# A change to a kernel

A Trainium2 kernel in raw Bass. Each change is traced through the code before it is run; then its result is given, and at the end why.

## The inputs

From the reference program:

~~~python
kernel_name = 'mk_xattn_ffn_d1_seqx_r4_4ace4d'
~~~

The reference program's inputs, by name, type and shape:

~~~text
x: float32 [32, 100, 256]
ctx_768: float32 [32, 361, 192]
L0_xattn_ln1_g: float32 [256]
L0_xattn_ln1_b: float32 [256]
L0_xattn_ln2_g: float32 [192]
L0_xattn_ln2_b: float32 [192]
L0_xattn_Wq: float32 [256, 256]
L0_xattn_bq: float32 [256]
L0_xattn_Wk: float32 [192, 256]
L0_xattn_bk: float32 [256]
L0_xattn_Wv: float32 [192, 256]
L0_xattn_bv: float32 [256]
L0_xattn_Wo: float32 [256, 256]
L0_xattn_bo: float32 [256]
L0_ffn_ws1: float32 [256, 256]
L0_ffn_bs1: float32 [256]
L0_ffn_ws2: float32 [256, 256]
L0_ffn_bs2: float32 [256]
L0_ffn_We1: float32 [31, 256, 256]
L0_ffn_Be1: float32 [31, 256]
L0_ffn_We2: float32 [31, 256, 256]
L0_ffn_Be2: float32 [31, 256]
L0_ffn_Wr: float32 [256, 31]
L0_ffn_br: float32 [31]
~~~

## The kernel

This version passes the check below. Parts that the changes do not touch are left out, as marked.

~~~python
import concourse.bass as bass
from concourse import mybir
from contextlib import ExitStack
F32 = mybir.dt.float32
BF16 = mybir.dt.bfloat16
I32 = mybir.dt.int32
U32 = mybir.dt.uint32
ALU = mybir.AluOpType
ACT = mybir.ActivationFunctionType
AX = mybir.AxisListType
P = 128
B, LQ, LK = 32, 100, 361
D1, D2, E = 256, 192, 256
NE, TOP = 31, 3
INTER = 256
# ... lines 16 to 20 left out
TOKENS = B * LQ
TILES = TOKENS // P
S_E = 8
CAP = TOKENS + P
ROUTED_TILES = (TOKENS * TOP - NE) // P + NE
LIST_END = TOKENS + NE * CAP
FULL_FIRST = (TOKENS * TOP - NE * (P - 1) + P - 1) // P
REC = NE + 8
RQ = D2 + 1
# ... lines 30 to 38 stand in the diff
        self.fixed = isinstance(j, int)
    def back(self, k):
        return At(self.j, self.r - k, self.n)
    def count(self, k=0):
        assert self.r + k >= 0
        return self.r + k if self.fixed else self.j * self.n + (self.r + k)
    def has(self, k):
        assert self.fixed or self.r >= k
        return self.r >= k
    def slot(self, m):
        return self.r % m
    def turn(self, m, k=0):
        assert self.r // m + k >= 0
        return self.r // m + k if self.fixed else self.j * (self.n // m) + (self.r // m + k)
def alone(eng):
    eng.nop(nofuse=True)
def walk(eng, step, lo, hi, n, head=0, tail=0):
# ... lines 56 to 59 left out
    with eng.Fori(0, passes) as j:
        for r in range(lo + head, lo + head + n):
            step(At(j, r, n))
    for i in range(lo + head + n * passes, hi):
# ... lines 64 to 70 stand in the diff
def ends(i):
    return LAST.index(i) if i in LAST else None
ALONE = [t for t in range(TILES) if LAST[t] + 5 >= B]
def batch(i):
    return i if 0 <= i < B else None
def ended(i):
# ... lines 77 to 83 stand in the diff
    with stack:
        def sb(name, shape, dt=F32):
            return stack.enter_context(nc.sbuf_tensor(name, shape, dt))
        def ring(n, name, shape, dt=F32):
            return [sb(f"{name}{i}", shape, dt) for i in range(n)]
        def two(name, shape, dt=F32):
# ... lines 90 to 96 stand in the diff
        w2_all = sb("w2_all", [P, NE + 1, 2 * D1])
        tok = sb("tok", [P, 2, TOKENS])
        b1_all = sb("b1_all", [P, NE + 1, 2])
        b2_all = sb("b2_all", [P, 4, D1])
        ident = sb("ident", [P, P])
        ones, tri = sb("ones", [P, P], BF16), sb("tri", [P, P], BF16)
# ... lines 103 to 109 stand in the diff
        bank = [stack.enter_context(nc.psum_tensor(f"bank{i}", [P, 512], F32)) for i in range(8)]
        wqt_s, wo_s, bo_s, wk_aug, wv_aug, rows_s = (
# ... lines 112 to 115 left out
        over = {1: [w1_all[:, EARLY1:NE, :].rearrange("p e n -> p (e n)"), 0],
                2: [w2_all[:, EARLY2:NE, :].rearrange("p e n -> p (e n)"), 0]}
        def lend(which, parts, width):
            area, at = over[which]
            over[which][1] += width
            assert over[which][1] <= area.shape[1], (which, over[which][1])
            return area[0:parts, at:at + width]
        c_sb = [lend(2, P, 3 * D2).rearrange("p (t d) -> p t d", d=D2) for _ in range(SLOTS)]
# ... lines 124 to 130 stand in the diff
        ones_f = w2_all[:, 16, 0:P]
        cols_s = sb("cols_s", [P, 16])
        g1_s, b1_s, bq_s, bk_s, bv_s = (cols_s[:, 2 * k:2 * k + 2] for k in range(5))
# ... lines 134 to 169 stand in the diff
        z1_ps, q_ps = bank[6][:, 0:2 * P], bank[6][:, 2 * P:4 * P]
        attn_ps = bank[7][:, 0:OW]
        down_ps = [bank[0][:, 0:D1], bank[1][:, 0:D1]]
        up_ps = [bank[2][:, 0:2 * P], bank[3][:, 0:2 * P]]
        tile_ps = [bank[4][:, 0:2 * P], bank[5][:, 0:2 * P]]
        last_ps = [bank[k][:, 0:D1] for k in (4, 5, 6, 7, 1, 0)]
        count_ps, table_ps = bank[4][:, 0:NE], bank[5][:, 0:3 * NT]
        query_weights_in, value_weights_in, cols_in, small_in, made, shared_in, expert_in = sems(
            "query_weights_in", "value_weights_in", "cols_in", "small_in", "made", "shared_in", "expert_in")
        router_in, router_ready, fold_t_made, fold_t_ready, router_made, x_dev_made, x_part_made, parts_read = sems(
# ... lines 180 to 187 stand in the diff
            "aug_ready", "folds_made", "fold_q_ready", "qs_ready", "folds_ready", "dve_chain", "ctx_stat6", "x_stat6", "ctx_stats",
# ... lines 189 to 195 left out
        (h_transposed, h_t_copied, logit_sum, top_vals, neg_made, top_idx, idx_float, picks_made, mask_made,
         msum_made, meta_made, rank_made, slot_sum, slot_picks, slots_made, rsum_made, gates_made) = sems(
            "h_transposed", "h_t_copied", "logit_sum", "top_vals", "neg_made", "top_idx", "idx_float",
# ... lines 199 to 237 stand in the diff
            return eng.value_load(table[0:1, col:col + 1, t.r:t.r + 1].rearrange("a b c -> a (b c)"),
                                  min_val=0 if col == 0 else TOKENS, max_val=top)
        def rated_wait(eng, t):
            if t in ALONE:
                eng.wait_ge(resid_rstd, ALONE.index(t) + 1)
            else:
# ... lines 244 to 251 stand in the diff
            def load_ctx(b):
# ... lines 253 to 255 left out
                sp.dma_start(c_sb[b % SLOTS], ctx_t[b].rearrange("p (t d) -> p t d", d=D2)).then_inc(c_in[b % SLOTS], 16)
            def load_x(t):
# ... lines 258 to 264 stand in the diff
            load_ctx(0)
            sp.dma_start(wv_aug[:, :, 0:D2], wvt.rearrange("(c p) e -> p c e", p=P)).then_inc(value_weights_in, 16)
# ... lines 267 to 270 left out
            def step(i):
# ... lines 272 to 274 left out
                    load_x(starts(i + 4))
# ... lines 276 to 285 stand in the diff
                    sp.dma_start(w2_all[:, NE, :], w2[NE]).then_inc(shared_in, 16)
                if 1 <= i <= len(w1_order):
                    e = w1_order[i - 1]
                    sp.dma_start(w1_all[:, e, :], w1[e]).then_inc(expert_in, 16)
                if 1 <= i <= len(w2_order):
                    e = w2_order[i - 1]
                    if e == 10:
# ... lines 293 to 346 stand in the diff
                if t.has(XS):
                    sp.wait_ge(y_made, t.count(S_E + 1 - XS))
                alone(sp)
                first = table_entry(sp, t, 1, LIST_END)
# ... lines 351 to 355 left out
            sp.wait_ge(pads_out, (len(PADS_SP) + 1) * 16)
# ... lines 357 to 373 stand in the diff
            n = [0]
            def const(ins):
                n[0] += 1
                ins.then_inc(made, 1)
                return n[0]
# ... lines 379 to 398 left out
            const(pool.iota(iota_slot[:, :], pattern=[[CAP, NE]], base=TOKENS, channel_multiplier=0,
# ... lines 400 to 431 stand in the diff
                    pool.wait_ge(mask_made, t + 1)
                    if t >= 1:
# ... lines 434 to 439 stand in the diff
                    pool.wait_ge(slots_made, t + 1)
                    pool.wait_ge(meta_made, t + 1)
                    alone(pool)
                    for k in range(TOP):
                        pool.indirect_dma_start(xs, bass.IndirectOffsetOnAxis(ap=slot[s4][:, k:k + 1], axis=0),
                                                h_sb[s4][:, :], None).then_inc(scattered[s4], 16)
            pool.wait_ge(made, MADE)
# ... lines 447 to 467 stand in the diff
        @block.scalar
        def _(act):
            act.dma_start(cols_s[:, :], cols).then_inc(cols_in, 16)
            act.dma_start(rows_s.rearrange("p c n -> p (c n)"), rows.partition_broadcast(P)).then_inc(cols_in, 16)
# ... lines 472 to 486 left out
            def step(i):
# ... lines 488 to 511 left out
                if t is not None:
# ... lines 513 to 515 left out
                    if t >= 2:
                        act.wait_ge(gates_made, t - 1)
                    alone(act)
# ... lines 519 to 525 stand in the diff
                    act.activation(tok[:, 0, of_batch(b)], mix_ps, ACT.Copy)
# ... lines 527 to 546 left out
                if t is not None:
                    act.wait_ge(h_transposed, t + 1)
                    act.activation(tok[:, :, cut(t)], h_ps.rearrange("p (c q) -> p c q", c=2), ACT.Copy).then_inc(h_t_copied, 1)
                x = starts(i + 1)
                if x is not None:
# ... lines 552 to 563 stand in the diff
                if u.has(2):
                    act.wait_ge(down_made, u.count(-1))
                for m in range(2):
                    ins = act.activation(up[s][:, m * P:m * P + P], up_ps[s][:, m * P:m * P + P], ACT.Gelu,
# ... lines 568 to 571 left out
            for i in STEPS:
                if i == B + 1:
# ... lines 574 to 579 stand in the diff
            for u in range(2, S_E):
# ... lines 581 to 590 left out
            def routed(t):
                copy_t(t.back(-1))
                e = bass.ds(table_entry(act, t, 0, NE - 1), 1)
# ... lines 594 to 601 stand in the diff
                gelu_shared(S_E + NT + k)
        @block.vector
        def _(dve):
            def step(i):
# ... lines 606 to 608 left out
                if new is not None:
                    dve.wait_ge(c_in[new % SLOTS], (new // SLOTS + 1) * 16)
                    for k in range(3):
# ... lines 612 to 618 stand in the diff
                    dve.tensor_scalar(x_part[m2][:, :], attn_ps[:, RB:RB + NE], x_dev[:, mixed % 8:mixed % 8 + 1], None,
# ... lines 620 to 635 stand in the diff
                    dve.tensor_reduce(negmax[s][:, :], bank[s][0:LQ, 0:LK], AX.X, ALU.max, negate=True).then_inc(rowmax_made, 1)
# ... lines 637 to 646 stand in the diff
                    alone(dve)
                    dve.max(rec[r2][:, NE:NE + 8], rec[r2][:, 0:NE]).then_inc(top_vals, 1)
# ... lines 649 to 672 stand in the diff
                    dve.tensor_copy(h_sb[r4][:, WHO:WHO + TOP], idx8[r2][:, 0:TOP]).then_inc(idx_float, 1)
                if ranked is not None:
                    k2, k4 = ranked % 2, ranked % SLOTS
# ... lines 676 to 685 stand in the diff
                    dve.tensor_tensor(picks[r2][:, :, :], iota_e[:, :].unsqueeze(1).to_broadcast([P, TOP, NE]),
                                      h_sb[r4][:, WHO:WHO + TOP].unsqueeze(2).to_broadcast([P, TOP, NE]),
                                      ALU.is_equal).then_inc(picks_made, 1)
                if ranked is not None:
                    dve.wait_ge(slot_sum, ranked + 1)
                    dve.tensor_tensor(slotp[k2][:, :, :], picks[k2][:, :, :],
                                      slotf[k2][:, :].unsqueeze(1).to_broadcast([P, TOP, NE]),
# ... lines 693 to 699 stand in the diff
                        dve.wait_ge(msum_made, routed - 1)
                        dve.wait_ge(gates_made, routed - 1)
# ... lines 702 to 710 left out
                if new is not None:
                    n2 = new % 2
                    dve.wait_ge(ctx_stat6, new + 1)
                    if new_x is not None:
# ... lines 715 to 729 stand in the diff
                    dve.scalar_tensor_tensor(gates_all[:, ranked, 0:NE], exps[k2][:, :], rsum[k2][:, 0:1], mask[k2][:, :],
# ... lines 731 to 737 stand in the diff
                ins.then_inc(late_steps, 1)
# ... lines 739 to 825 left out
            late(dve.tensor_scalar(row0[0:1, 1, :], table_ps[0:1, NT:2 * NT], float(P), None, ALU.mult))
# ... lines 827 to 832 stand in the diff
                e = table_entry(dve, n, 0, NE - 1)
                if n.has(2):
                    dve.wait_ge(up_made, n.count(S_E - 1))
                dve.tensor_copy(w1b[n.slot(2)][:, :], w1_all[:, bass.ds(e, 1), :].rearrange("p o n -> p (o n)"))\
                   .then_inc(w1_ready, 1)
            def evac(t):
                s, sx = t.slot(2), t.slot(XS)
# ... lines 840 to 866 stand in the diff
            for t in range(NT - 2):
# ... lines 868 to 889 stand in the diff
                pe.wait_ge(x_norm, t + 1)
# ... lines 891 to 1139 left out
            for k, t in enumerate(late_tiles):
                u = S_E + NT + k
                if k + 1 < len(late_tiles):
                    up_shared(u + 1, late_tiles[k + 1])
# ... lines 1144 to 1150 stand in the diff
    import concourse.bacc as bacc
# ... lines 1152 to 1166 left out
    rows = np.zeros(2 * D1, np.float32)
# ... lines 1168 to 1189 left out
~~~

## The check

Each version is built for the chip and then run in the instruction-level simulator with its race detector on. The run must end, and the outputs must be finite and agree with the reference within bounds. A version can fail by a data race, a semaphore race, a deadlock, NaN or inf, wrong values, a read of memory that it has not written, or a refusal by the build. The simulator fills memory that was never written with NaN and refuses most reads of bytes that still belong to an earlier tile.

## Change 1, to the kernel above

~~~diff
--- before.py
+++ after.py
@@ -30,9 +30,11 @@
 QX = D2C + NE
 RA, RB = D1 + 1, D1 + 1 + NE
 OW = RB + NE
-WHO, EXPS, SUM, TOKEN = D1, D1 + TOP, D1 + 2 * TOP, D1 + 2 * TOP + 1
-ROW = TOKEN + 1
+WHO, EXPS, DST, SUM = D1, D1 + TOP, D1 + 2 * TOP, D1 + 3 * TOP
+ROW = SUM + 1
 SLOTS = 4
+XS = 6
+SPARE = XS * P
 class At:
     def __init__(self, j, r, n):
         self.j, self.r, self.n = j, r, n
@@ -64,7 +66,7 @@
         step(At(0, i, n))
 FIRST = [(P * t) // LQ for t in range(TILES)]
 LAST = [min(B - 1, (P * t + P - 1) // LQ) for t in range(TILES)]
-EARLY1, EARLY2 = 23, 18
+EARLY1, EARLY2 = 24, 18
 GROUPS = [(8, 11), (0, 1), (11, 14), (1, 3), (14, 17), (3, 5), (17, 20), (5, 7), (20, 23), (7, 8), (23, 25)]
 def starts(i):
     return FIRST.index(i) if i in FIRST else None
@@ -77,7 +79,7 @@
     return sum(1 for b in LAST if b <= i)
 def program(nc, x, ctx_t, cols, rows, wqt, wkt, wvt, wo, bo, w1, be1, w2, b2, wr, br, out):
     xs = nc.dram_tensor("expert_rows_in", [LIST_END + P, ROW], F32, kind="Internal").ap()
-    sums = [nc.dram_tensor(f"sum{k}", [TOKENS + P, D1], F32, kind="Internal").ap() for k in range(3)]
+    routed_rows = nc.dram_tensor("routed_rows", [SPARE + TOP * TOKENS, D1], F32, kind="Internal").ap()
     flat_x = x.rearrange("b t d -> (b t) d")
     flat_out = out.rearrange("b t d -> (b t) d")
     stack = ExitStack()
@@ -90,7 +92,6 @@
             return ring(2, name, shape, dt)
         def sems(*names):
             return [stack.enter_context(nc.semaphore(n)) for n in names]
-        XS = 6
         NT = ROUTED_TILES
         W = XS
         w1_all = sb("w1_all", [P, NE + 1, 2 * INTER])
@@ -103,7 +104,9 @@
         gates_all = sb("gates_all", [P, 28, NE + 1])
         gates_t = sb("gates_t", [P, 7, P])
         iota_slot, iota_e, tile_no = sb("iota_slot", [P, NE]), sb("iota_e", [P, NE]), sb("tile_no", [P, 1])
-        token_no = sb("token_no", [P, TILES])
+        spare_no = sb("spare_no", [P, XS])
+        base = sb("base", [P, TILES, D1])
+        shift = sb("shift", [P, 2, 39])
         pad_row = sb("pad_row", [1, NE], I32)
         pad_rows = sb("pad_rows", [P, ROW])
         msum = two("msum", [P, NE], BF16)
@@ -124,7 +127,12 @@
         z1 = [lend(2, P, D1) for _ in range(2)]
         zt0, zt1 = [lend(2, P, LK) for _ in range(2)], [lend(2, D2C, LK) for _ in range(2)]
         z = [lend(2, P, 3 * (D2 + 1)).rearrange("p (t d) -> p t d", d=D2 + 1) for _ in range(SLOTS)]
-        x_sb = [lend(1, P, D1) for _ in range(8)]
+        rec = [lend(1, P, REC) for _ in range(2)]
+        x_part, logit_part, exps, slotf = ([lend(1, P, NE) for _ in range(2)] for _ in range(4))
+        fold_o0, fold_o1 = lend(1, P, OW), lend(1, QX, OW)
+        assert over[1][1] <= 4 * INTER
+        over[1][1] = 4 * INTER
+        x_sb = [base[:, t, :] for t in range(TILES)]
         probs = [lend(1, LQ, LK) for _ in range(2)]
         probs_t = [lend(1, P, 3 * LQ).rearrange("p (t q) -> p t q", q=LQ) for _ in range(2)]
         z1t = [lend(1, P, 2 * P) for _ in range(2)]
@@ -134,36 +142,43 @@
         g2_0, g2_1, b2_0, b2_1 = cols_s[:, 10:11], cols_s[0:D2C, 11:12], cols_s[:, 12:13], cols_s[0:D2B, 13:14]
         bo_c = cols_s[:, 14:16]
         uq = sb("uq", [P, 2])
-        fold_q = sb("fold_q", [P, 2, RQ + NE])
+        w1b_all = sb("w1b_all", [P, 2, 2 * INTER])
+        fold_q = lend(1, P, 2 * (RQ + NE)).rearrange("p (c n) -> p c n", c=2)
+        first = w1b_all.rearrange("p s n -> p (s n)")
+        stats = first[:, 0:39 * 20].rearrange("p (i k n) -> p i k n", k=5, n=4)
+        dst_no = first[:, 780:855].rearrange("p (t k) -> p t k", k=TOP)
+        c6 = [first[:, 855 + 18 * k:873 + 18 * k].rearrange("p (k n) -> p k n", n=6) for k in range(2)]
+        x6, r6 = ([first[:, 891 + 12 * j + 6 * k:897 + 12 * j + 6 * k] for k in range(2)] for j in range(2))
+        br_s = first[:, 915:915 + NE]
+        wr_s = lend(1, P, 2 * NE).rearrange("p (c e) -> p c e", c=2)
         centred = fold_q[:, :, RQ:RQ + NE]
-        fold_o0, fold_o1 = sb("fold_o0", [P, OW]), sb("fold_o1", [QX, OW])
         fold_t = wqt_s[:, :, 0:RQ]
         qs0, qs1 = sb("qs0", [P, 2]), sb("qs1", [QX, 2])
         x_dev = sb("x_dev", [P, 8])
-        x_part, logit_part = two("x_part", [P, NE]), two("logit_part", [P, NE])
-        wr_s, br_s = sb("wr_s", [P, 2, NE]), sb("br_s", [P, NE])
         mhalf, eps_cols = sb("mhalf", [P, 5]), sb("eps_cols", [P, 5])
-        c6, x6, mv, rs = two("c6", [P, 3, 6]), two("x6", [P, 6]), two("mv", [P, 5, 2]), two("rs", [P, 2, 5])
-        r6 = two("r6", [P, 6])
         negmax, negtop, rinv, rsum = two("negmax", [LQ, 1]), two("negtop", [P, 1]), two("rinv", [P, 1]), two("rsum", [P, 1])
-        rec, idx8, exps = two("rec", [P, REC]), two("idx8", [P, 8], U32), two("exps", [P, NE])
-        picks, mask = two("picks", [P, TOP, NE]), two("mask", [P, NE], BF16)
-        slotf, slotp, slot = two("slotf", [P, NE]), two("slotp", [P, TOP, NE]), ring(SLOTS, "slot", [P, TOP], I32)
+        idx8, mask = two("idx8", [P, 8], U32), two("mask", [P, NE], BF16)
+        spread = gates_t[:, 4:7, :].rearrange("p g q -> p (g q)")[:, 0:4 * TOP * NE].rearrange("p (a k e) -> p a k e", k=TOP, e=NE)
+        picks, slotp = [spread[:, k] for k in range(2)], [spread[:, 2 + k] for k in range(2)]
+        slot = ring(SLOTS, "slot", [P, TOP], I32)
         xt = ring(XS, "xt", [P, ROW])
-        y_sb = ring(XS, "y_sb", [P, D1])
-        h_sb, resid = xt[0:SLOTS], y_sb[0:SLOTS]
-        xtt, up, w1b = two("xtt", [P, 2 * P]), two("up", [P, 2 * P]), two("w1b", [P, 2 * INTER])
+        places = [tok[:, k // 4, D1 * (k % 4):D1 * (k % 4 + 1)] for k in range(8)]
+        y_sb, xtt = places[0:XS], places[XS:8]
+        h_sb = xt[0:SLOTS]
+        up = two("up", [P, 2 * P])
+        w1b = [w1b_all[:, k, :] for k in range(2)]
         cnt_i, cnt_s = sb("cnt_i", [P, 2, NE], I32), sb("cnt_s", [P, 2, NE], I32)
-        ntile, cum, below, unit = (sb(n, [P, 2 * NE]) for n in ("ntile", "cum", "below", "unit"))
-        own_full = sb("own_full", [P, NE])
+        ntile, cum, below, unit = (xt[4][:, 2 * NE * k:2 * NE * (k + 1)] for k in range(4))
+        row0 = xt[5][0:1, 0:2 * NT].rearrange("p (k t) -> p k t", k=2)
+        own_full = xt[5][:, 2 * NT:2 * NT + NE]
         tcol = sb("tcol", [P, 8])
         diag = sb("diag", [P, 3, NT], BF16)
-        table, tile_e = sb("table", [1, 2, NT], I32), sb("tile_e", [P, NT])
-        row0 = sb("row0", [1, 2, NT])
+        table, tile_e = sb("table", [1, 2, NT], I32), gates_all.rearrange("p k e -> p (k e)")[:, 0:NT]
         token = ring(XS, "token", [P, 1], I32)
-        own_exp, gate, inverse = two("own_exp", [P, TOP]), two("gate", [P, 1]), two("inverse", [P, 1])
-        part0, part1 = w1_all[:, 0:TILES, 0:D1], w1_all[:, 0:TILES, D1:2 * D1]
-        part2 = w2_all[:, 0:TILES, 0:D1]
+        own, gate, inverse = two("own", [P, 2, TOP]), two("gate", [P, 2]), two("inverse", [P, 1])
+        FIRST_ROWS = 20
+        rows1 = w1_all[:, 0:30, :].rearrange("p e n -> p (e n)").rearrange("p (t k n) -> p t k n", k=TOP, n=D1)
+        rows2 = w2_all[:, 0:9, :].rearrange("p e n -> p (e n)")[:, 0:6 * TOP * D1].rearrange("p (t k n) -> p t k n", k=TOP, n=D1)
         zt_ps0, zt_ps1 = bank[2], bank[3]
         probs_ps, rank_ps = bank[4][:, 0:3 * LQ], bank[4][:, 320:320 + NE]
         mix_ps, mix2_ps, h_ps = bank[5][:, 0:LQ], bank[7][:, 384:384 + LQ], bank[5][:, 256:256 + 2 * P]
@@ -180,8 +195,6 @@
             "router_in", "router_ready", "fold_t_made", "fold_t_ready", "router_made", "x_dev_made", "x_part_made", "parts_read")
         x_in = sems(*[f"x_in{s}" for s in range(8)])
         c_in = sems(*[f"c_in{s}" for s in range(SLOTS)])
-        h_out = sems(*[f"h_out{s}" for s in range(SLOTS)])
-        base_out = sems(*[f"base_out{s}" for s in range(SLOTS)])
         scattered = sems(*[f"scattered{s}" for s in range(SLOTS)])
         (aug_ready, folds_made, fold_q_ready, qs_ready, folds_ready, dve_chain, ctx_stat6, x_stat6, ctx_stats, ctx_var, ctx_rstd,
          ctx_norm, x_norm) = sems(
@@ -199,39 +212,33 @@
             "picks_made", "mask_made", "msum_made", "meta_made", "rank_made", "slot_sum", "slot_picks", "slots_made",
             "rsum_made", "gates_made")
         (counts_made, late_steps, pads_ready, pads_out, pool_pads_out, diag_made, table_spread, table_made, gates_transposed,
-         gates_t_copied, spare_ready) = sems(
+         gates_t_copied) = sems(
             "counts_made", "late_steps", "pads_ready", "pads_out", "pool_pads_out", "diag_made", "table_spread", "table_made",
-            "gates_transposed", "gates_t_copied", "spare_ready")
+            "gates_transposed", "gates_t_copied")
         tile_in = sems(*[f"tile_in{s}" for s in range(XS)])
-        added = sems("added0", "added1", "added2")
+        put = sems(*[f"put{s}" for s in range(XS)])
+        base_scaled, first_shifts, last_shifts = sems("base_scaled", "first_shifts", "last_shifts")
         (tile_transposed, tile_t_copied, w1_ready, up_made, act_made, down_made, y_made, token_ready, picked,
          inverse_made, gate_made) = sems(
             "tile_transposed", "tile_t_copied", "w1_ready", "up_made", "act_made", "down_made", "y_made", "token_ready",
             "picked", "inverse_made", "gate_made")
         rows_in = sems(*[f"rows_in{g}" for g in range(len(GROUPS))])
-        third_in = sems(*[f"third_in{g}" for g in range(len(GROUPS))])
-        sum_made, final_made, final_out = sems("sum_made", "final_made", "final_out")
-        MADE = 25
+        shared_added, sum_made, final_out = sems("shared_added", "sum_made", "final_out")
+        MADE = 28
         IDENT_MADE = 4
         LATE = 21
         STEPS = range(-2, B + 5)
+        assert len(STEPS) == 39
         w1_order, w2_order = list(range(EARLY1)), list(range(EARLY2))
-        FILL_STEP = 24
-        EXPERT_DMAS = EARLY1 + EARLY2 + 8
+        FILL_STEP, SHIFT_STEP = 24, 20
+        EXPERT_DMAS = EARLY1 + EARLY2 + 5
         PADS_SP, PADS_POOL = range(0, 20), range(20, NE)
-        final_at, n_final = {}, 0
-        for lo, hi in GROUPS:
-            if lo < S_E:
-                n_final += 1
-                for t in range(lo, hi):
-                    final_at[t] = n_final
-            else:
-                for t in range(lo, hi):
-                    n_final += 1
-                    final_at[t] = n_final
         late_tiles = [t for lo, hi in GROUPS if lo >= S_E for t in range(lo, hi)]
         def cut(t):
             return slice(t * P, t * P + P)
+        def rows_at(lo, hi):
+            assert hi <= FIRST_ROWS or lo >= FIRST_ROWS
+            return rows1[:, lo:hi] if hi <= FIRST_ROWS else rows2[:, lo - FIRST_ROWS:hi - FIRST_ROWS]
         def of_batch(b):
             return slice(b * LQ, b * LQ + LQ)
         def table_entry(eng, t, col, top):
@@ -244,8 +251,8 @@
                 eng.wait_ge(ctx_rstd, LAST[t] + 6)
         def pad_start(eng, e):
             return eng.value_load(pad_row[0:1, e:e + 1], min_val=TOKENS, max_val=LIST_END - P)
-        def adds(t, back=0):
-            return t.turn(3, 1 - back // 3) * 16
+        def st(i):
+            return stats[:, i + 2, :, :]
         block = stack.enter_context(nc.Block())
         @block.sync
         def _(sp):
@@ -258,7 +265,7 @@
                 if t >= 8:
                     sp.wait_ge(resid_made, t - 7)
                     alone(sp)
-                sp.dma_start(x_sb[t % 8], flat_x[cut(t), :]).then_inc(x_in[t % 8], 16)
+                sp.dma_start(x_sb[t], flat_x[cut(t), :]).then_inc(x_in[t % 8], 16)
             sp.dma_start(wk_aug[:, :, 0:D2], wkt.rearrange("(c p) e -> p c e", p=P)).then_inc(query_weights_in, 16)
             sp.dma_start(wqt_s[:, :, :], wqt.rearrange("(c p) e -> p c e", p=P)).then_inc(query_weights_in, 16)
             load_x(0)
@@ -276,10 +283,6 @@
                 if i == FILL_STEP:
                     sp.wait_ge(made, MADE)
                     alone(sp)
-                    sp.dma_start(sums[2].rearrange("(k p) n -> p k n", p=P),
-                                 pad_rows[:, 0:D1].unsqueeze(1).to_broadcast([P, TILES + 1, D1])).then_inc(spare_ready, 16)
-                    for k in range(2):
-                        sp.dma_start(sums[k][TOKENS:TOKENS + P, :], pad_rows[:, 0:D1]).then_inc(spare_ready, 16)
                     sp.dma_start(xs[LIST_END:LIST_END + P, :], pad_rows[:, :]).then_inc(pads_out, 16)
                 if i == FILL_STEP + 2:
                     sp.dma_start(w1_all[:, NE, :], w1[NE]).then_inc(shared_in, 16)
@@ -293,54 +296,37 @@
                         sp.wait_ge(folds_ready, 2)
                         alone(sp)
                     sp.dma_start(w2_all[:, e, :], w2[e]).then_inc(expert_in, 16)
-                t = ends(i - 5)
-                if t is not None:
-                    sp.wait_ge(h_made, t + 1)
-                    alone(sp)
-                    sp.dma_start(sums[0][cut(t), :], resid[t % SLOTS][:, :]).then_inc(base_out[t % SLOTS], 16)
-                    sp.dma_start(sums[1][cut(t), :], h_sb[t % SLOTS][:, 0:D1]).then_inc(h_out[t % SLOTS], 16)
             def late1(lo, hi):
                 sp.dma_start(w1_all[:, lo:hi, :], w1[lo:hi].rearrange("e p n -> p e n")).then_inc(expert_in, 16)
             def late2(lo, hi):
                 sp.dma_start(w2_all[:, lo:hi, :], w2[lo:hi].rearrange("e p n -> p e n")).then_inc(expert_in, 16)
             def late_weights(i):
-                if i == B - 3:
-                    sp.wait_ge(resid_made, 20)
-                    alone(sp)
-                    late1(24, 25)
                 if i == B - 1:
                     sp.wait_ge(ctx_norm, B)
                     alone(sp)
                     late2(18, 22)
-                    sp.wait_ge(resid_made, 22)
-                    alone(sp)
-                    late1(25, 26)
                 if i == B + 1:
                     sp.wait_ge(scores_made, B)
                     sp.wait_ge(x_transposed, TILES)
                     alone(sp)
                     late2(22, 26)
-                    sp.wait_ge(resid_made, 24)
-                    alone(sp)
-                    late1(26, 27)
                 if i == B + 2:
                     sp.wait_ge(mix_made, B)
                     sp.wait_ge(q_made, TILES)
                     alone(sp)
                     late2(26, 31)
-                    late1(27, 31)
+                    late1(26, 31)
             for i in STEPS:
                 step(i)
                 late_weights(i)
-            sp.wait_ge(resid_made, TILES)
+            sp.wait_ge(gates_made, TILES)
             alone(sp)
-            late1(23, 24)
+            late1(24, 26)
             def pad(e):
                 sp.dma_start(xs[bass.ds(pad_start(sp, e), P), :], pad_rows[:, :]).then_inc(pads_out, 16)
             sp.wait_ge(pads_ready, 1)
             for s in range(SLOTS):
                 sp.wait_ge(scattered[s], len(range(s, TILES, SLOTS)) * TOP * 16)
-                sp.wait_ge(h_out[s], len(range(s, TILES, SLOTS)) * 16)
             sp.wait_ge(table_made, 1)
             def load(t):
                 s = t.slot(XS)
@@ -357,17 +343,19 @@
             sp.wait_ge(pool_pads_out, len(PADS_POOL) * 16)
             for t in range(FULL_FIRST, NT):
                 load(At(0, t, W))
-            for s in range(3):
-                sp.wait_ge(added[s], len(range(s, NT, 3)) * 16)
-            def rows_of(dram, lo, hi):
-                return dram[lo * P:hi * P, :].rearrange("(k p) n -> p k n", p=P)
+            for s in range(XS):
+                sp.wait_ge(put[s], len(range(s, NT, XS)) * 16)
             for g, (lo, hi) in enumerate(GROUPS):
-                sp.dma_start(part0[:, lo:hi, :], rows_of(sums[0], lo, hi)).then_inc(rows_in[g], 16)
-                sp.dma_start(part1[:, lo:hi, :], rows_of(sums[1], lo, hi)).then_inc(rows_in[g], 16)
-                sp.dma_start(part2[:, lo:hi, :], rows_of(sums[2], lo, hi)).then_inc(third_in[g], 16)
+                rows = routed_rows[SPARE + TOP * lo * P:SPARE + TOP * hi * P, :]
+                sp.dma_start(rows_at(lo, hi).rearrange("p t k n -> p t (k n)"),
+                             rows.rearrange("(t p k) n -> p t (k n)", p=P, k=TOP)).then_inc(rows_in[g], 16)
             for g, (lo, hi) in enumerate(GROUPS):
-                sp.wait_ge(final_made, final_at[hi - 1])
-                sp.dma_start(rows_of(flat_out, lo, hi), part0[:, lo:hi, :]).then_inc(final_out, 16)
+                if lo < S_E:
+                    sp.wait_ge(sum_made, TOP * g + TOP)
+                else:
+                    sp.wait_ge(shared_added, late_tiles.index(hi - 1) + 1)
+                alone(sp)
+                sp.dma_start(flat_out[lo * P:hi * P, :].rearrange("(t p) n -> p t n", p=P), base[:, lo:hi, :]).then_inc(final_out, 16)
             sp.wait_ge(final_out, len(GROUPS) * 16)
         @block.gpsimd
         def _(pool):
@@ -400,32 +388,33 @@
                             allow_small_or_imprecise_dtypes=True))
             const(pool.iota(tile_no[:, :], pattern=[[0, 1]], base=0, channel_multiplier=1,
                             allow_small_or_imprecise_dtypes=True))
-            const(pool.memset(pad_rows[:, 0:SUM], 0.0))
+            const(pool.memset(pad_rows[:, 0:WHO], 0.0))
+            const(pool.memset(pad_rows[:, WHO:EXPS], -1.0))
+            const(pool.memset(pad_rows[:, EXPS:SUM], 0.0))
             const(pool.memset(pad_rows[:, SUM:SUM + 1], 1.0))
-            const(pool.iota(pad_rows[:, TOKEN:TOKEN + 1], pattern=[[0, 1]], base=TOKENS, channel_multiplier=1,
+            const(pool.iota(dst_no.rearrange("p t k -> p (t k)"), pattern=[[TOP * P, TILES], [1, TOP]], base=SPARE, channel_multiplier=TOP,
                             allow_small_or_imprecise_dtypes=True))
-            const(pool.iota(token_no[:, :], pattern=[[P, TILES]], base=0, channel_multiplier=1,
+            const(pool.iota(spare_no[:, :], pattern=[[P, XS]], base=0, channel_multiplier=1,
                             allow_small_or_imprecise_dtypes=True))
+            const(pool.memset(stats[:, :, 4, :], 0.0))
             const(pool.memset(gates_all[:, 0:TILES, NE:NE + 1], 1.0))
             k = const(pool.memset(gates_all[:, TILES:28, :], 0.0))
             assert k == MADE, k
             pool.wait_ge(made, MADE)
             alone(pool)
             def step(i):
-                t, b, s = ends(i - 3), batch(i + 2), i % 2
+                t, b, m = ends(i - 3), batch(i + 2), st(i)
                 n = 4 if t is None else 5
                 if b is not None:
                     pool.wait_ge(ctx_stats, b + 1)
-                    if b >= 2:
-                        pool.wait_ge(x_dev_made, sum(1 for f in FIRST if f <= b - 2))
-                    pool.tensor_tensor(rs[s][:, 0, 0:n], mv[s][:, 0:n, 1], eps_cols[:, 0:n], ALU.add).then_inc(ctx_var, 1)
+                    pool.tensor_tensor(m[:, 0:n, 2], m[:, 0:n, 1], eps_cols[:, 0:n], ALU.add).then_inc(ctx_var, 1)
                     pool.wait_ge(ctx_var, b + 1)
-                    pool.tensor_tensor(rs[s][:, 1, 0:n], rs[s][:, 0, 0:n], mhalf[:, 0:n], ALU.pow).then_inc(ctx_rstd, 1)
+                    pool.tensor_tensor(m[:, 0:n, 3], m[:, 0:n, 2], mhalf[:, 0:n], ALU.pow).then_inc(ctx_rstd, 1)
                 elif t is not None:
                     pool.wait_ge(resid_stats, t + 1)
-                    pool.tensor_tensor(rs[s][:, 0, 4:5], mv[s][:, 4:5, 1], eps_cols[:, 4:5], ALU.add).then_inc(resid_var, 1)
+                    pool.tensor_tensor(m[:, 4:5, 2], m[:, 4:5, 1], eps_cols[:, 4:5], ALU.add).then_inc(resid_var, 1)
                     pool.wait_ge(resid_var, ALONE.index(t) + 1)
-                    pool.tensor_tensor(rs[s][:, 1, 4:5], rs[s][:, 0, 4:5], mhalf[:, 4:5], ALU.pow).then_inc(resid_rstd, 1)
+                    pool.tensor_tensor(m[:, 4:5, 3], m[:, 4:5, 2], mhalf[:, 4:5], ALU.pow).then_inc(resid_rstd, 1)
                 t = ends(i - 4)
                 if t is not None and t < TILES - 1:
                     s = t % 2
@@ -434,6 +423,10 @@
                         pool.wait_ge(rank_made, t)
                         pool.wait_ge(msum_made, t)
                     pool.tensor_tensor(msum[1 - s][:, :], msum[s][:, :], mask[s][:, :], ALU.add).then_inc(msum_made, 1)
+                if i == SHIFT_STEP:
+                    pool.tensor_scalar(shift[:, 0, 0:18], stats[:, 0:18, 4, 3], 1.0, None, ALU.add).then_inc(first_shifts, 1)
+                    pool.scalar_tensor_tensor(shift[:, 1, 0:18], stats[:, 0:18, 4, 0], -1.0, stats[:, 0:18, 4, 3],
+                                              ALU.mult, ALU.mult).then_inc(first_shifts, 1)
                 t = ends(i - 5)
                 if t is not None:
                     s4 = t % SLOTS
@@ -447,21 +440,15 @@
             for i in STEPS:
                 step(i)
             pool.wait_ge(pads_ready, 1)
-            for s in range(SLOTS):
-                pool.wait_ge(base_out[s], len(range(s, TILES, SLOTS)) * 16)
-                pool.wait_ge(h_out[s], len(range(s, TILES, SLOTS)) * 16)
-            pool.wait_ge(spare_ready, 48)
-            def add(t):
-                s, sx = t.slot(3), t.slot(XS)
+            def put_rows(t):
+                sx = t.slot(XS)
                 pool.wait_ge(token_ready, t.count(1))
                 pool.wait_ge(y_made, t.count(S_E + 1))
-                if t.has(3):
-                    pool.wait_ge(added[s], adds(t, 3))
                 alone(pool)
-                pool.indirect_dma_start(sums[s], bass.IndirectOffsetOnAxis(ap=token[sx][:, 0:1], axis=0),
-                                        y_sb[sx][:, :], None, compute_op=ALU.add).then_inc(added[s], 16)
+                pool.indirect_dma_start(routed_rows, bass.IndirectOffsetOnAxis(ap=token[sx][:, 0:1], axis=0),
+                                        y_sb[sx], None).then_inc(put[sx], 16)
             for t in range(NT):
-                add(At(0, t, W))
+                put_rows(At(0, t, W))
                 if t % 3 == 1 and t // 3 < len(PADS_POOL):
                     e = PADS_POOL[t // 3]
                     pool.dma_start(xs[bass.ds(pad_start(pool, e), P), :], pad_rows[:, :]).then_inc(pool_pads_out, 16)
@@ -519,7 +506,7 @@
                     act.activation(exps[s][:, :], rec[s][:, 0:NE], ACT.Exp, bias=negtop[s][:, 0:1],
                                    accum_out=h_sb[s4][:, SUM:SUM + 1])
                     act.activation(h_sb[s4][:, EXPS:EXPS + TOP], rec[s][:, NE:NE + TOP], ACT.Exp, bias=negtop[s][:, 0:1])
-                    act.activation(h_sb[s4][:, TOKEN:TOKEN + 1], token_no[:, t:t + 1], ACT.Copy).then_inc(meta_made, 1)
+                    act.activation(h_sb[s4][:, DST:DST + TOP], dst_no[:, t, :], ACT.Copy).then_inc(meta_made, 1)
                 b = batch(i - 2)
                 if b is not None:
                     act.wait_ge(mix1_made, b + 1)
@@ -552,12 +539,16 @@
                     act.wait_ge(ctx_rstd, i + 2)
                     if x >= 8:
                         act.wait_ge(x_part_made, x - 7)
-                    met = rs[(i + 1) % 2]
-                    act.activation(x_dev[:, x % 8:x % 8 + 1], met[:, 0, 3:4], ACT.Copy, scale=met[:, 1, 3:4]).then_inc(x_dev_made, 1)
+                    met = st(i - 1)
+                    act.activation(x_dev[:, x % 8:x % 8 + 1], met[:, 3, 2:3], ACT.Copy, scale=met[:, 3, 3:4]).then_inc(x_dev_made, 1)
                 t = ends(i - 4)
                 if t is not None:
                     act.wait_ge(top_vals, t + 1)
                     act.activation(negtop[t % 2][:, :], rec[t % 2][:, NE:NE + 1], ACT.Copy, scale=-1.0).then_inc(neg_made, 1)
+            def scale_base(t):
+                i = LAST[t] + 5
+                act.activation(base[:, t, :], base[:, t, :], ACT.Identity, bias=shift[:, 1, i:i + 1],
+                               scale=shift[:, 0, i:i + 1]).then_inc(base_scaled, 1)
             def gelu(u, e):
                 s = u.slot(2)
                 act.wait_ge(up_made, u.count(1))
@@ -574,6 +565,11 @@
                     act.wait_ge(gates_transposed, 4)
                     act.activation(gates_t[:, 0:4, :].rearrange("p g q -> p (g q)"), bank[6][:, :], ACT.Copy).then_inc(gates_t_copied, 1)
                 step(i)
+                if SHIFT_STEP + 2 <= i < SHIFT_STEP + 2 + S_E:
+                    t = i - SHIFT_STEP - 2
+                    act.wait_ge(first_shifts, 2)
+                    act.wait_ge(h_made, t + 1)
+                    scale_base(t)
                 if i == B + 1:
                     gelu_shared(0)
                     gelu_shared(1)
@@ -594,8 +590,12 @@
                 gelu(t.back(-S_E), e)
             act.wait_ge(table_made, 1)
             copy_t(At(0, 0, W))
+            act.wait_ge(last_shifts, 2)
+            act.wait_ge(h_made, TILES)
             for t in range(NT - 1):
                 routed(At(0, t, W))
+                if t % 2 == 1 and S_E + t // 2 < TILES:
+                    scale_base(S_E + t // 2)
             t = At(0, NT - 1, W)
             gelu(t.back(-S_E), bass.ds(table_entry(act, t, 0, NE - 1), 1))
             for k in range(len(late_tiles)):
@@ -612,7 +612,7 @@
                         ins = dve.bn_stats(c6[new % 2][:, k, :], c_sb[new % SLOTS][:, k, :])
                     ins.then_inc(ctx_stat6, 1)
                 if mixed is not None:
-                    m2, m4 = mixed % 2, mixed % SLOTS
+                    m2 = mixed % 2
                     dve.wait_ge(attn_made, mixed + 1)
                     dve.reciprocal(rinv[m2][:, :], attn_ps[:, D1:D1 + 1]).then_inc(rinv_made, 1)
                     dve.wait_ge(x_dev_made, mixed + 1)
@@ -620,16 +620,14 @@
                                       ALU.mult).then_inc(x_part_made, 1)
                 if mixed is not None:
                     dve.wait_ge(rinv_made, mixed + 1)
-                    if mixed >= SLOTS:
-                        dve.wait_ge(base_out[m4], (mixed // SLOTS) * 16)
-                    dve.scalar_tensor_tensor(resid[m4][:, :], attn_ps[:, 0:D1], rinv[m2][:, 0:1], x_sb[mixed % 8], ALU.mult,
+                    dve.scalar_tensor_tensor(base[:, mixed, :], attn_ps[:, 0:D1], rinv[m2][:, 0:1], x_sb[mixed], ALU.mult,
                                              ALU.add).then_inc(resid_made, 1)
                     dve.wait_ge(x_part_made, mixed + 1)
                     dve.scalar_tensor_tensor(logit_part[m2][:, :], attn_ps[:, RA:RA + NE], rinv[m2][:, 0:1], x_part[m2][:, :],
                                              ALU.mult, ALU.add).then_inc(parts_read, 1)
                 if mixed is not None:
                     dve.wait_ge(resid_made, mixed + 1)
-                    dve.bn_stats(r6[m2][:, :], resid[m4][:, :]).then_inc(resid_stat6, 1)
+                    dve.bn_stats(r6[m2][:, :], base[:, mixed, :]).then_inc(resid_stat6, 1)
                 if rated is not None:
                     s = rated % 2
                     dve.wait_ge(scores_made, rated + 1)
@@ -637,10 +635,9 @@
                 if routed is not None:
                     r2, r4 = routed % 2, routed % SLOTS
                     rated_wait(dve, routed)
-                    rp = (i - 1) % 2
                     if routed >= 2:
                         dve.wait_ge(meta_made, routed - 1)
-                    dve.scalar_tensor_tensor(rec[r2][:, 0:NE], logit_part[r2][:, :], rs[rp][:, 1, 4:5], br_s[:, :], ALU.mult,
+                    dve.scalar_tensor_tensor(rec[r2][:, 0:NE], logit_part[r2][:, :], st(i - 1)[:, 4, 3:4], br_s[:, :], ALU.mult,
                                              ALU.add).then_inc(logit_sum, 1)
                 if routed is not None:
                     dve.wait_ge(logit_sum, routed + 1)
@@ -649,24 +646,23 @@
                 if mixed is not None:
                     dve.wait_ge(resid_stat6, mixed + 1)
                     alone(dve)
-                    dve.bn_aggr(mv[i % 2][:, 4, :], r6[m2][:, :]).then_inc(resid_stats, 1)
+                    dve.bn_aggr(st(i)[:, 4, 0:2], r6[m2][:, :]).then_inc(resid_stats, 1)
                 if routed is not None:
                     dve.wait_ge(top_vals, routed + 1)
                     alone(dve)
                     dve.max_index(idx8[r2][:, :], rec[r2][:, NE:NE + 8], rec[r2][:, 0:NE]).then_inc(top_idx, 1)
                 if met is not None:
-                    s, s4 = met % 2, met % SLOTS
+                    s4 = met % SLOTS
                     dve.wait_ge(ctx_rstd, met + 1)
                     if met >= SLOTS:
                         dve.wait_ge(mix_made, met + 1 - SLOTS)
                     for k in range(3):
-                        ins = dve.tensor_scalar(z[s4][:, k, 0:D2], c_sb[s4][:, k, :], mv[s][:, k, 0:1],
-                                                rs[s][:, 1, k:k + 1], ALU.subtract, ALU.mult)
+                        ins = dve.tensor_scalar(z[s4][:, k, 0:D2], c_sb[s4][:, k, :], st(i - 1)[:, k, 0:1],
+                                                st(i - 1)[:, k, 3:4], ALU.subtract, ALU.mult)
                     ins.then_inc(ctx_norm, 1)
                 if routed is not None:
                     if routed >= SLOTS:
                         o = routed - SLOTS
-                        dve.wait_ge(h_out[r4], (o // SLOTS + 1) * 16)
                         dve.wait_ge(scattered[r4], (o // SLOTS + 1) * 16 * TOP)
                         dve.wait_ge(h_transposed, o + 1)
                     dve.wait_ge(top_idx, routed + 1)
@@ -676,10 +672,9 @@
                     dve.wait_ge(rank_made, ranked + 1)
                     dve.tensor_tensor(slotf[k2][:, :], rank_ps, iota_slot[:, :], ALU.add).then_inc(slot_sum, 1)
                 if met_x is not None:
-                    s = met % 2
                     if met_x >= 2:
                         dve.wait_ge(x_transposed, met_x - 1)
-                    dve.tensor_scalar(z1[met_x % 2], x_sb[met_x % 8], mv[s][:, 3, 0:1], rs[s][:, 1, 3:4],
+                    dve.tensor_scalar(z1[met_x % 2], x_sb[met_x], st(i - 1)[:, 3, 0:1], st(i - 1)[:, 3, 3:4],
                                       ALU.subtract, ALU.mult).then_inc(x_norm, 1)
                 if routed is not None:
                     dve.wait_ge(idx_float, routed + 1)
@@ -693,7 +688,7 @@
                                       ALU.mult).then_inc(slot_picks, 1)
                 if new_x is not None:
                     dve.wait_ge(x_in[new_x % 8], (new_x // 8 + 1) * 16)
-                    dve.bn_stats(x6[new_x % 2][:, :], x_sb[new_x % 8]).then_inc(x_stat6, 1)
+                    dve.bn_stats(x6[new_x % 2][:, :], x_sb[new_x]).then_inc(x_stat6, 1)
                 if routed is not None:
                     dve.wait_ge(picks_made, routed + 1)
                     if routed >= 2:
@@ -715,15 +710,15 @@
                         dve.wait_ge(x_stat6, new_x + 1)
                     alone(dve)
                     if new_x is not None:
-                        dve.bn_aggr(mv[n2][:, 3, :], x6[new_x % 2][:, :])
+                        dve.bn_aggr(st(i)[:, 3, 0:2], x6[new_x % 2][:, :])
                     for k in range(3):
-                        ins = dve.bn_aggr(mv[n2][:, k, :], c6[n2][:, k, :])
+                        ins = dve.bn_aggr(st(i)[:, k, 0:2], c6[n2][:, k, :])
                     ins.then_inc(ctx_stats, 1)
                 if ranked is not None:
                     dve.wait_ge(meta_made, ranked + 1)
                     dve.reciprocal(rsum[k2][:, :], h_sb[k4][:, SUM:SUM + 1]).then_inc(rsum_made, 1)
                 if routed is not None:
-                    dve.tensor_scalar(h_sb[r4][:, 0:D1], resid[r4][:, :], mv[rp][:, 4, 0:1], rs[rp][:, 1, 4:5], ALU.subtract,
+                    dve.tensor_scalar(h_sb[r4][:, 0:D1], base[:, routed, :], st(i - 1)[:, 4, 0:1], st(i - 1)[:, 4, 3:4], ALU.subtract,
                                       ALU.mult).then_inc(h_made, 1)
                 if ranked is not None:
                     dve.wait_ge(rsum_made, ranked + 1)
@@ -731,7 +726,8 @@
                                              ALU.mult, ALU.mult).then_inc(gates_made, 1)
             def evac_shared(u):
                 dve.wait_ge(down_made, u + 1)
-                dve.tensor_copy(tok[:, :, cut(u)], down_ps[u % 2].rearrange("p (c q) -> p c q", c=2)).then_inc(y_made, 1)
+                dve.wait_ge(base_scaled, u + 1)
+                dve.tensor_tensor(base[:, u, :], base[:, u, :], down_ps[u % 2], ALU.add).then_inc(y_made, 1)
             steps = [0]
             def late(ins):
                 steps[0] += 1
@@ -827,6 +823,7 @@
             late(dve.tensor_tensor(table[0:1, 1, :], row0[0:1, 0, :], row0[0:1, 1, :], ALU.add))
             late(dve.tensor_copy(table[0:1, 0, :], table_ps[0:1, 2 * NT:3 * NT]))
             dve.nop(nofuse=True).then_inc(table_made, 1)
+            dve.wait_ge(gates_transposed, 7)
             late(dve.tensor_copy(tile_e[:, :], table_ps[:, 2 * NT:3 * NT]))
             assert steps[0] == LATE, steps[0]
             def fetch_w1(n):
@@ -840,27 +837,33 @@
                 dve.wait_ge(down_made, t.count(S_E + 1))
                 dve.wait_ge(inverse_made, t.count(1))
                 dve.wait_ge(gate_made, t.count(1))
-                dve.tensor_scalar(y_sb[sx][:, :], down_ps[s], gate[s][:, 0:1], inverse[s][:, 0:1], ALU.mult,
+                dve.tensor_scalar(y_sb[sx], down_ps[s], gate[s][:, 0:1], inverse[s][:, 0:1], ALU.mult,
                                   ALU.mult).then_inc(y_made, 1)
             def tile(t, more=True):
                 s, sx = t.slot(2), t.slot(XS)
                 dve.wait_ge(tile_in[sx], t.turn(XS, 1) * 16)
-                if t.has(XS):
-                    dve.wait_ge(added[t.slot(3)], adds(t, XS))
-                dve.tensor_copy(token[sx][:, :], xt[sx][:, TOKEN:TOKEN + 1]).then_inc(token_ready, 1)
-                dve.scalar_tensor_tensor(own_exp[s][:, :], xt[sx][:, WHO:WHO + TOP], tile_e[:, t.r:t.r + 1],
-                                         xt[sx][:, EXPS:EXPS + TOP], ALU.is_equal, ALU.mult).then_inc(picked, 1)
+                own_rows = xt[sx][:, EXPS:EXPS + 2 * TOP].rearrange("p (a k) -> p a k", k=TOP)
+                dve.scalar_tensor_tensor(own[s][:, :, :], xt[sx][:, WHO:WHO + TOP].unsqueeze(1).to_broadcast([P, 2, TOP]),
+                                         tile_e[:, t.r:t.r + 1], own_rows, ALU.is_equal, ALU.mult).then_inc(picked, 1)
                 dve.reciprocal(inverse[s][:, :], xt[sx][:, SUM:SUM + 1]).then_inc(inverse_made, 1)
+                dve.wait_ge(picked, t.count(1))
+                dve.tensor_reduce(gate[s][:, :], own[s][:, :, :], AX.X, ALU.add).then_inc(gate_made, 1)
                 if more:
                     fetch_w1(t.back(-2))
-                dve.wait_ge(picked, t.count(1))
-                dve.tensor_reduce(gate[s][:, :], own_exp[s][:, :], AX.X, ALU.add).then_inc(gate_made, 1)
+                dve.wait_ge(gate_made, t.count(1))
+                if t.has(XS):
+                    dve.wait_ge(put[sx], t.turn(XS) * 16)
+                dve.tensor_tensor(token[sx][:, :], gate[s][:, 1:2], spare_no[:, sx:sx + 1], ALU.max).then_inc(token_ready, 1)
                 evac(t)
+            dve.wait_ge(ctx_rstd, B)
+            dve.wait_ge(resid_rstd, len(ALONE))
+            dve.tensor_scalar(shift[:, 0, 18:39], stats[:, 18:39, 4, 3], 1.0, None, ALU.add).then_inc(last_shifts, 1)
+            dve.scalar_tensor_tensor(shift[:, 1, 18:39], stats[:, 18:39, 4, 0], -1.0, stats[:, 18:39, 4, 3],
+                                     ALU.mult, ALU.mult).then_inc(last_shifts, 1)
             for u in range(4, S_E - 2):
                 evac_shared(u)
             dve.wait_ge(expert_in, 16 * EXPERT_DMAS)
-            for s in range(SLOTS):
-                dve.wait_ge(base_out[s], len(range(s, TILES, SLOTS)) * 16)
+            dve.wait_ge(last_shifts, 2)
             for u in range(S_E - 2, S_E):
                 fetch_w1(At(0, u - S_E + 2, W))
                 evac_shared(u)
@@ -868,22 +871,21 @@
                 tile(At(0, t, W))
             for t in range(NT - 2, NT):
                 tile(At(0, t, W), more=False)
+            dve.wait_ge(base_scaled, TILES)
+            def add_late(k):
+                t = late_tiles[k]
+                dve.wait_ge(down_made, S_E + NT + k + 1)
+                dve.tensor_tensor(base[:, t, :], base[:, t, :], last_ps[k % 6], ALU.add).then_inc(shared_added, 1)
             for g, (lo, hi) in enumerate(GROUPS):
-                dve.wait_ge(rows_in[g], 32)
-                dve.tensor_tensor(part0[:, lo:hi, :], part0[:, lo:hi, :], part1[:, lo:hi, :], ALU.add).then_inc(sum_made, 1)
-                dve.wait_ge(sum_made, 2 * g + 1)
-                dve.wait_ge(third_in[g], 16)
-                dve.tensor_tensor(part0[:, lo:hi, :], part0[:, lo:hi, :], part2[:, lo:hi, :], ALU.add).then_inc(sum_made, 1)
-                dve.wait_ge(sum_made, 2 * g + 2)
-                if lo < S_E:
-                    rows = part0[:, lo:hi, :].rearrange("p k (c q) -> p k c q", c=2)
-                    dve.tensor_tensor(rows, rows, tok[:, :, lo * P:hi * P].rearrange("p c (k q) -> p k c q", q=P),
-                                      ALU.add).then_inc(final_made, 1)
-                else:
+                dve.wait_ge(rows_in[g], 16)
+                for k in range(TOP):
+                    if k > 0:
+                        dve.wait_ge(sum_made, TOP * g + k)
+                    dve.tensor_tensor(base[:, lo:hi, :], base[:, lo:hi, :], rows_at(lo, hi)[:, :, k, :], ALU.add).then_inc(sum_made, 1)
+                if lo >= S_E:
+                    dve.wait_ge(sum_made, TOP * g + TOP)
                     for t in range(lo, hi):
-                        k = late_tiles.index(t)
-                        dve.wait_ge(down_made, S_E + NT + k + 1)
-                        dve.tensor_tensor(part0[:, t, :], part0[:, t, :], last_ps[k % 6], ALU.add).then_inc(final_made, 1)
+                        add_late(late_tiles.index(t))
         @block.tensor
         def _(pe):
             def turn_x(t):
@@ -1144,7 +1146,7 @@
                 if k in (4, 5):
                     pe.wait_ge(y_made, S_E + NT - 5 + k)
                 if k >= 6:
-                    pe.wait_ge(final_made, final_at[late_tiles[k - 6]])
+                    pe.wait_ge(shared_added, k - 5)
                 down_shared(u, t, last_ps[k % 6])
 def kernel(**inputs):
     import numpy as np
~~~

### Trace

1. Hunks in order.
- Record layout: WHO 256, EXPS 259, DST 262, SUM 265, ROW 266; XS and SPARE = 768 become globals. EARLY1 becomes 24.
- DRAM `sums` becomes `routed_rows`.
- SBUF: new `base`, `shift`, `spare_no`. `x_sb` becomes views of `base`. `rec`, `exps`, `fold_o*`, `fold_q`, `wr_s` move into lent w1 space. `stats`, `dst_no`, `c6`, `x6`, `r6`, `br_s` become views of `w1b_all`. `picks`/`slotp` move into `gates_t`, `y_sb`/`xtt` into `tok`, late scratch into `xt[4]`/`xt[5]`, `tile_e` into `gates_all`.
- Semaphores: `h_out`, `base_out`, `added`, `third_in`, `final_made` and `spare_ready` go; `put`, `base_scaled`, `first_shifts`, `last_shifts` and `shared_added` come. MADE is 28.
- SP: residual stores go, late loads and the final gather change.
- Pool: constants, per-step statistics, shifts and plain indirect puts.
- ACT: DST copy, `x_dev` source, `scale_base`.
- DVE: statistics go to `st(i)`; token selection and final sums change. PE: one wait is renamed.

2. Space. w1_all and w2_all take 131072 B per partition, tok 25600, base 25600, b1/b2/ident/ones/tri 5120, gates_all and gates_t 7168, w1b_all 4096, xt 6384, up 2048. The small tensors (pad_rows 1064, shift 312, cnt 496, diag 630, table 840, the rest) bring the visible sum to about 211766 B. The Trainium skill (SBUF) gives about 208 KiB usable, 212992 B. It fits if the left-out lines 112 to 115 allocate nothing sizeable; they cannot be judged.

3. Lent area. 24 to 30 is 7 × 512 = 3584 columns. rec 78, eight 31-column tensors 248 and fold_o 2 × 319 make 964, under 1024. Then from 1024: probs 722, probs_t 600, z1t 512, fold_q 448, wr_s 62, ending at 3368. `late1(26, 31)` follows `mix_made` B and `q_made` 25; `late1(24, 26)` follows `gates_made` 25. The last readers of rec, exps and slotf precede that gate. Closed.

4. Counts. Pad memsets go from one to three (+2) and the stats memset adds one; iotas stay at two. 25 + 3 = 28 matches. Late DMAs are three late2 and two late1, matching `EARLY1 + EARLY2 + 5`. `rows1` is 30 × 512 = 20 × 768 and `rows2` 9 × 512 = 6 × 768; no group crosses 20.

5. `w1b_all` aliases: stats 39 × 20 = 780, dst_no to 855, c6 to 891, x6/r6 to 915, br_s to 946, inside 1024. Can `fetch_w1` overwrite unread statistics? It follows `dve.wait_ge(last_shifts, 2)`, and the pool's read of 0:18 is covered through `first_shifts`, ACT and `base_scaled`. Closed.

6. Shift index. Tile t is aggregated at step LAST[t]+3, slot LAST[t]+5, which `scale_base` uses. t=0: slot 6. t=7: LAST 10, slot 15, inside the first 18. t=24: slot 36, inside 39. base × (1 + rstd) − mean × rstd is resid + h. ACT waits for h_made before overwriting base. Closed.

7. Statistics, first trips. The pool does `pool.tensor_tensor(m[:, 0:n, 2], m[:, 0:n, 1], eps_cols[:, 0:n], ALU.add)` with n = 4 or 5, so row 3 is always read while a batch exists. Who writes `m[:, 3, 1]`? Only `if new_x is not None: dve.bn_aggr(st(i)[:, 3, 0:2], ...)`. The memset covers only `stats[:, :, 4, :]`.
FIRST is 0, 1, 2, 3, 5, 6, 7, 8, 10, ... since 128 × 4 // 100 = 5. Batch 4 starts no x tile. ACT's pairing `starts(i + 1)` with `st(i - 1)` shows that step j aggregates x for starts(j + 2).
- Step −2 (batch 0): row 3 of slot 0 is written.
- Step 1 (batch 3): slot 3 is written.
- Step 2 (batch 4): new_x is None; rows 0 to 2 of slot 4 are written, row 3 is not.
The pool then waits `ctx_stats` 5, satisfied, and reads columns 0:4 of slot 4, row 3 included.

8. Could something else have written those bytes? Slot 4 row 3 is w1b_all column 4 × 20 + 12 = 92, with element 1 at 93. Before the routed phase w1b_all is reached only through stats (0 to 779) and the other views from 780 on. `fetch_w1` comes much later. No initializer covers column 93. In the kernel before, `mv` had two slots; steps −2 and −1 wrote row 3 of both (batches 0 and 1 start tiles 0 and 1), so step 2 read stale finite values. With one slot per step that cover is lost. The value is NaN by the simulator's fill.

9. Does the NaN reach an output? `x_dev` and z1 use row 3 only when x exists, and shift uses row 4 alone, memset or written. So it stays in row 3. Yet it is a non-finite operand on the way, which the check counts. Seven of 32 batches have this gap, first batch 4.

10. Remaining places. The pool's first shift reads its pow result of step 15: DVE waits ctx_rstd before normalizing and signals later ctx_stats, which the pool waits for. Closed. `spread` uses 372 of 384 columns of gates_t; its readers finish before the last gates. Closed. `tile_e` waits `gates_transposed` 7. Closed. y_sb covers tok columns of tiles 0 to 7 and is written after `down_made` S_E+1, by which time the shared tiles are through. xtt is written by `copy_t`, whose preceding shared gelu lines are partly left out. Routed pads carry WHO = −1, so gate[1] is 0 and `max` with spare_no picks rows 0 to 767. Real destinations begin at 768 and are unique, as the DMA page requires of scatter indices. Put waits: `put[sx]` at turn × 16 before token reuse, and y_sb is written after it. Closed.

11. Final sums. `sum_made` is waited between successive adds on the same base, later groups wait it before `add_late`, and PE's `shared_added` k−5 matches the reused bank. base_scaled reaches 8 + 17 = 25 by routed tile 33. No cycle appears.

12. Ranking. The unwritten row 3 in pool step 2 is certain on every schedule and comes early. Tight space and legality of the pool's `scalar_tensor_tensor` remain only possible. The read is of unwritten memory, and those bytes hold the NaN fill. Forecast: a NaN arises on the way at step 2, in the variance add or its power.

Verdict before the run: it produces NaN or inf (chance of passing: 30 in 100).

### Result

The version was refused by the build.

~~~text
ValueError: I-2592: Engine Pool is invalid for TensorScalarPtr instruction. Must be DVE. A scalar_tensor_tensor runs only on the Vector engine (DVE), and the compiler refuses the program. Use nc.vector.scalar_tensor_tensor
  line 1189, in kernel: program(nc, *args)
  line 360, in program: @block.gpsimd
  line 441, in _: step(i)
  line 428, in step: pool.scalar_tensor_tensor(shift[:, 1, 0:18], stats[:, 0:18, 4, 0], -1.0, stats[:, 0:18, 4, 3],
~~~

## Trying a fix

The build message refuses `scalar_tensor_tensor` on Pool: line 428, reached from the step call at 441, forms `shift[:, 1, 0:18]` as (mean × -1.0) × rstd. The change added this line; step 12 left its legality open. The other printed `scalar_tensor_tensor` calls are on `dve`. A repair can supply the same product from Pool operations that the build takes. Pool already uses `tensor_tensor` and immediate `tensor_scalar`; keeping it there leaves DVE's order alone. The negation reads the product, so it needs a wait for count 2, and ACT must wait for 3. Step 7's separate fault is mended too: `m[:, 0:n, 1]` reads row 3 when `new_x` is None. DVE can fill that row from `c6` before `ctx_stats`; a Pool memset might race DVE's early row-3 writes.

~~~diff
--- before.py
+++ after.py
@@ -426,6 +426,7 @@
                 if i == SHIFT_STEP:
                     pool.tensor_scalar(shift[:, 0, 0:18], stats[:, 0:18, 4, 3], 1.0, None, ALU.add).then_inc(first_shifts, 1)
-                    pool.scalar_tensor_tensor(shift[:, 1, 0:18], stats[:, 0:18, 4, 0], -1.0, stats[:, 0:18, 4, 3],
-                                              ALU.mult, ALU.mult).then_inc(first_shifts, 1)
+                    pool.tensor_tensor(shift[:, 1, 0:18], stats[:, 0:18, 4, 0], stats[:, 0:18, 4, 3], ALU.mult).then_inc(first_shifts, 1)
+                    pool.wait_ge(first_shifts, 2)
+                    pool.tensor_scalar(shift[:, 1, 0:18], shift[:, 1, 0:18], -1.0, None, ALU.mult).then_inc(first_shifts, 1)
                 t = ends(i - 5)
                 if t is not None:
@@ -568,5 +569,5 @@
                 if SHIFT_STEP + 2 <= i < SHIFT_STEP + 2 + S_E:
                     t = i - SHIFT_STEP - 2
-                    act.wait_ge(first_shifts, 2)
+                    act.wait_ge(first_shifts, 3)
                     act.wait_ge(h_made, t + 1)
                     scale_base(t)
@@ -712,4 +713,6 @@
                     if new_x is not None:
                         dve.bn_aggr(st(i)[:, 3, 0:2], x6[new_x % 2][:, :])
+                    else:
+                        dve.bn_aggr(st(i)[:, 3, 0:2], c6[n2][:, 0, :])
                     for k in range(3):
                         ins = dve.bn_aggr(st(i)[:, k, 0:2], c6[n2][:, k, :])
~~~

Pool now multiplies, waits for both increments and negates; ACT waits for the third, so it reads finished shifts. Every Pool variance add over rows 0 to 3 finds row 3 written, and its filler is read by no x tile. No storage is added, and `MADE` stays 28. The risks left are the tight space, the aliases over `w1b_all` and `tok`, and the left-out lines, any of which may hide another fault behind the refused build. Chance of passing: 62 in 100.

The patched version was refused by the build.

~~~text
IndexError: too many indices for AP: access pattern is 1-dimensional, but 3 were indexed
  line 1192, in kernel: program(nc, *args)
  line 604, in program: @block.vector
  line 874, in _: tile(At(0, t, W))
  line 849, in tile: dve.scalar_tensor_tensor(own[s][:, :, :], xt[sx][:, WHO:WHO + TOP].unsqueeze(1).to_broadcast([P, 2, TOP]),
~~~

### A second try, on top of the first

The first fault is gone: the build passed the Pool call at 428 and ACT's steps. Another one that it hid now shows on DVE. Line 849, in `tile`, indexes `own[s][:, :, :]`, and an access pattern of one dimension met three indices. The change renamed `own_exp` to `own` and defined it through `two` as two tensors of shape [P, 2, TOP], which take three indices. Indexing a two-dimensional access pattern with the integer `s` gives one of one dimension. So `own` is likely rebound in the left-out lines 739 to 825 of the DVE block, where the build resolves the name. The repair needs a name that nothing rebinds. `own_exp` served in the kernel that passed; it returns at the definition and both uses, shape unchanged. The other operands take two indices or none, so they do not fit.

~~~diff
--- before.py
+++ after.py
@@ -176,5 +176,5 @@
         table, tile_e = sb("table", [1, 2, NT], I32), gates_all.rearrange("p k e -> p (k e)")[:, 0:NT]
         token = ring(XS, "token", [P, 1], I32)
-        own, gate, inverse = two("own", [P, 2, TOP]), two("gate", [P, 2]), two("inverse", [P, 1])
+        own_exp, gate, inverse = two("own_exp", [P, 2, TOP]), two("gate", [P, 2]), two("inverse", [P, 1])
         FIRST_ROWS = 20
         rows1 = w1_all[:, 0:30, :].rearrange("p e n -> p (e n)").rearrange("p (t k n) -> p t k n", k=TOP, n=D1)
@@ -847,9 +847,9 @@
                 dve.wait_ge(tile_in[sx], t.turn(XS, 1) * 16)
                 own_rows = xt[sx][:, EXPS:EXPS + 2 * TOP].rearrange("p (a k) -> p a k", k=TOP)
-                dve.scalar_tensor_tensor(own[s][:, :, :], xt[sx][:, WHO:WHO + TOP].unsqueeze(1).to_broadcast([P, 2, TOP]),
+                dve.scalar_tensor_tensor(own_exp[s][:, :, :], xt[sx][:, WHO:WHO + TOP].unsqueeze(1).to_broadcast([P, 2, TOP]),
                                          tile_e[:, t.r:t.r + 1], own_rows, ALU.is_equal, ALU.mult).then_inc(picked, 1)
                 dve.reciprocal(inverse[s][:, :], xt[sx][:, SUM:SUM + 1]).then_inc(inverse_made, 1)
                 dve.wait_ge(picked, t.count(1))
-                dve.tensor_reduce(gate[s][:, :], own[s][:, :, :], AX.X, ALU.add).then_inc(gate_made, 1)
+                dve.tensor_reduce(gate[s][:, :], own_exp[s][:, :, :], AX.X, ALU.add).then_inc(gate_made, 1)
                 if more:
                     fetch_w1(t.back(-2))
~~~

All three printed places agree on `own_exp`, so the product has its three dimensions and the reduction fills both columns of `gate`. Shapes, sizes and counts stay as they were, so the rename adds no ordering risk. The build still has the rest of DVE and all of PE ahead, and nothing has been simulated: a race through the aliases in `tok`, `gates_t` or `w1b_all` may still be hidden. That keeps the chance moderate. Chance of passing: 66 in 100.

The patched version passed the check.

The runs confirm that the build takes the Pool product and negation, and that the version with `own_exp` passes; the patched version was not run on a chip. The rebinding of `own` was a guess at left-out lines, which the accepted rename supports but does not show. The patch cures the fault for the check. It gives up one fused operation for two with a wait between, and Pool keeps the first shifts. No run tested the row 3 filler alone.

## Why change 1 failed

The deciding rule comes from the first message: a `scalar_tensor_tensor` runs on the Vector engine and no other. Before the change, Pool's printed compute used other kinds. The unrolled `for i in STEPS: step(i)` reaches i = 20 while the program is being built, so the refusal precedes any simulated instruction. The operation for slots 18 to 38 is on `dve` and stays.

The second refusal follows Python's rule: an integer index on an access pattern drops a dimension, while on a list of tensors it picks one whole. A name bound again between its definition and its use, in the function that uses it or in one around it, is taken in its later meaning. The old name `own_exp` had kept clear of that; where `own` is bound again is not printed, so that part stays likely.

Row 3 is a separate matter. Two alternating slots had kept finite values there, and one slot per step has none to inherit. DVE's filler comes before `ctx_stats`, on which Pool waits.

On a chip. The build refuses this version, so no program exists and nothing reaches a chip.

The trace in hindsight. Step 12 went wrong. It named the legality of Pool's `scalar_tensor_tensor` as "only possible" and ranked it below a simulated NaN, although a build refusal always comes first. The printed kernel gave a clue, not a proof: every other printed `scalar_tensor_tensor` is on `dve`, while Pool's printed compute uses `tensor_tensor`, `memset` and `iota`. The two shifts brought two kinds not printed on Pool before, this one and `tensor_scalar`; the patched version keeps `tensor_scalar` there. Step 10 examined the ordering of the first shift and skipped the engine of the second.

The trace also did not weigh the rename of `own_exp` to `own`; the next refusal fell on a line that uses the new name. Step 1 passes over it. With lines 739 to 825 left out, it could have been marked as open, not settled.

Steps 7 and 8 found something real in the code: at step 2 slot 4 row 3 is read with n = 4 and no printed line wrote it. The patched version has DVE write it from `c6` when no x tile starts. No run shows how the check would have reported it. Step 9 says that the check counts a NaN on the way: the check's text asks for finite outputs and does not settle that by itself, but it lists a read of memory that the version has not written as a failure of its own. The "seven of 32 batches" recounts correctly from 25 tiles.

Step 2's fit is borne out by the patched version, whose allocations have the same sizes, though its item b1/b2/ident/ones/tri is 5376 B with b1_all's 256 B, not 5120 B; the total of 211766 B includes them. Step 4's total of 28 is right, but the pad memsets go from two to four, not from one to three.

To carry over. When a change puts an instruction kind on an engine that did not run it before, settle whether that engine accepts it before ranking any run-time fault; on Pool, `scalar_tensor_tensor` is refused by the build. Treat a renamed variable as open while lines between its definition and its use are left out.
